# A change to a kernel

A Trainium2 kernel in Tile. Each change is traced through the code before it is run; then its result is given, and at the end why.

## The inputs

The reference program's inputs, by name, type and shape:

~~~text
r_seq: int32 [1024, 50]
r_lengths: int32 [1024]
L0_rec_emb_table: float32 [100001, 128]
L0_rec_gamma: float32 [128]
L0_rec_beta: float32 [128]
~~~

## The kernel

This version passes the check below.

~~~python
from contextlib import ExitStack
import numpy as np
import concourse.bacc as bacc
import concourse.bass as bass
import concourse.tile as tile
from concourse import mybir
from concourse._compat import with_exitstack
from concourse.bass_utils import run_bass_kernel_spmd
from concourse.masks import make_identity
F32 = mybir.dt.float32
BF16 = mybir.dt.bfloat16
F32R = mybir.dt.float32r
I32 = mybir.dt.int32
U32 = mybir.dt.uint32
U8 = mybir.dt.uint8
AF = mybir.ActivationFunctionType
ALU = mybir.AluOpType
P = 128
BN_EPS = 1e-5
V_TH = 1.0
HALF = 1024
KQ = HALF // P
BANK = 512
GROUP = 6
AHEAD = 6
ONLY = 5
TWICE = 2
ASIDE = 2
SHIFT = TWICE + ASIDE
FURTHER = {5: 1, 6: 2}
BY_SYNC = (12, 22, 31, 40, 49)
AT_ONCE = 32
EARLY = 2
SPARED = 120
PICKED = range(42, 97, 3)
TURN = 17
WIDTHS = 4 * [2] + 4 * [3] + 13 * [6]
NARROW, MIDDLE = 4, 8
@with_exitstack
def rec_kernel(
    ctx: ExitStack,
    tc: tile.TileContext,
    seq: bass.AP,
    lengths: bass.AP,
    table: bass.AP,
    gamma: bass.AP,
    beta: bass.AP,
    out: bass.AP,
):
    nc = tc.nc
    B, T = seq.shape
    N, D = table.shape
    NB = B // P
    outs = out.rearrange("(p n) c -> n p c", n=NB)
    assert D == P and B == HALF and T <= P // 2
    ctx.enter_context(tc.manual_schedule())
    const = ctx.enter_context(tc.tile_pool(name="const", bufs=1))
    embp = ctx.enter_context(tc.tile_pool(name="embT", bufs=1))
    rowp = ctx.enter_context(tc.tile_pool(name="rows", bufs=1))
    beside = ExitStack()
    asidep = beside.enter_context(tc.tile_pool(name="aside", bufs=1))
    countA = const.tile([P, P], F32R, tag="countA", name="countA")
    held_rows = const.tile([P, BANK], F32, tag="countB", name="held_rows")
    ids = const.tile([P, B - BANK - P], F32, tag="countC", name="ids")
    ident = const.tile([P, P], F32, tag="ident", name="ident")
    picks = const.tile([P, len(PICKED)], I32, tag="picks", name="picks")
    ends = const.tile([P - SPARED, len(PICKED[::2])], I32, tag="ends", name="ends")
    turned_by = const.tile([TURN, 2], F32, tag="turned_by", name="turned_by")
    parts = -(-N // HALF)
    assert sum(WIDTHS) == parts
    held = AHEAD * GROUP + SHIFT
    rows = {}
    split = {}
    free = []
    def pair(i):
        free.append([embp.tile([P, HALF], F32R, tag=f"{x}{i}", name=f"{x}_{i}") for x in ("hi", "lo")])
    def size(q):
        return min(HALF, N - q * HALF)
    def deep(q):
        return -(-size(q) // KQ)
    def group(g):
        at = g if g < AHEAD else AHEAD - 2 + g % 2
        r = rowp.tile([P, GROUP, HALF], F32, tag=f"rows{at}", name=f"rows_{g}")
        for k in range(GROUP):
            rows[g * GROUP + SHIFT + k if g else k + ASIDE * (k >= TWICE)] = r[:, k, :]
        return r
    runs = table[: N // KQ * KQ, :].rearrange("(n k) d -> n (k d)", k=KQ)
    def turn_by(m):
        nc.gpsimd.indirect_dma_start(
            out=turned_by[:m, :],
            out_offset=None,
            in_=table.rearrange("n (k d) -> (n k) d", d=2),
            in_offset=bass.IndirectOffsetOnAxis(ap=picks[:m, 0:1].bitcast(U32), axis=0),
        )
    def rows_of(r, which, j):
        nc.gpsimd.indirect_dma_start(
            out=r,
            out_offset=None,
            in_=runs,
            in_offset=bass.IndirectOffsetOnAxis(ap=which[: r.shape[0], j : j + 1].bitcast(U32), axis=0),
        )
    def pick(r, q, engine):
        j = PICKED.index(q)
        rows_of(r[:SPARED, :], picks, j)
        if j % 2:
            engine.dma_start(out=r[SPARED:, :], in_=runs[q * P + SPARED : (q + 1) * P, :])
            turn_by(TURN)
        else:
            turn_by(4)
            rows_of(r[SPARED:, :], ends, j // 2)
            turn_by(5)
    def fetch(r, k, q, n):
        engine = nc.sync if q < held else nc.scalar
        n = min(n, parts - q)
        whole = n - (size(q + n - 1) < HALF)
        wide = whole - (whole == n and q + whole - 1 in PICKED)
        if wide:
            engine.dma_start(
                out=r[:, k : k + wide, :],
                in_=table[q * HALF : (q + wide) * HALF, :].rearrange("(q p k) d -> p q (k d)", p=P, k=KQ),
            )
        if wide < whole:
            pick(r[:, k + wide, :], q + wide, engine)
        if whole < n:
            full, rest = divmod(size(parts - 1), KQ)
            c1 = (parts - 1) * HALF
            r = r[:, k + whole, :]
            if rest:
                at = full - full % 32
                nc.vector.memset(r[at : at + 32, :], 0.0)
                engine.dma_start(
                    out=r[full : full + 1, : rest * D],
                    in_=table[c1 + full * KQ : N, :].rearrange("(o k) d -> o (k d)", o=1),
                )
            if full:
                engine.dma_start(
                    out=r[:full, :],
                    in_=table[c1 : c1 + full * KQ, :].rearrange("(p k) d -> p (k d)", k=KQ),
                )
    def turned(q, pt):
        r = rows.pop(q)
        if q == 0:
            nc.vector.memset(r[0:1, :D], 0.0)
        pw = deep(q)
        for k0 in range(0, HALF, P):
            nc.tensor.transpose(pt[:, k0 : k0 + pw], r[:pw, k0 : k0 + D], ident[:pw, :pw])
    def views(q, pt, hi, lo):
        pw = deep(q)
        return (
            pt.rearrange("d (k p) -> d p k", k=KQ)[:, :pw, :],
            hi[:, : pw * KQ].rearrange("d (p k) -> d p k", k=KQ),
            lo[:, : pw * KQ].rearrange("d (p k) -> d p k", k=KQ),
        )
    def prepare(q, pt):
        turned(q, pt)
        split[q] = hi, lo = free.pop(0)
        vp, vh, vl = views(q, pt, hi, lo)
        nc.scalar.copy(vh, vp)
        nc.vector.tensor_tensor(vl, vp, vh.bitcast(F32), ALU.subtract)
    def product(po, q, n, k0, kw):
        kw += kw % 2
        for j, part in enumerate(split[q]):
            nc.tensor.matmul(
                po[:, :kw],
                lhsT=counts[n],
                rhs=part[:, k0 : k0 + kw],
                start=j == 0,
                stop=j == 1,
            )
    def store(n, c0, o):
        nc.sync.dma_start(out=outs[n, :, c0 : c0 + o.shape[1]], in_=o)
    with ExitStack() as ph:
        once = ph.enter_context(tc.tile_pool(name="once", bufs=1))
        lp = ph.enter_context(tc.tile_pool(name="lif", bufs=1))
        sp = ph.enter_context(tc.tile_pool(name="stats", bufs=3))
        up = ph.enter_context(tc.tile_pool(name="uF", bufs=1))
        gp = ph.enter_context(tc.tile_pool(name="gather", bufs=2))
        accp = ph.enter_context(tc.tile_pool(name="acc", bufs=1, space=bass.MemoryType.PSUM))
        vp = ph.enter_context(tc.tile_pool(name="v", bufs=1, space=bass.MemoryType.PSUM))
        idx = once.tile([P, NB, T], I32, tag="idx", name="idx")
        nc.sync.dma_start(out=idx, in_=seq.rearrange("(p n) t -> p n t", n=NB))
        len_i = once.tile([P, NB], I32, tag="len_i", name="len_i")
        nc.sync.dma_start(out=len_i, in_=lengths.rearrange("(p n) -> p n", n=NB))
        r0 = once.tile([P, D], F32, tag="r0", name="r0")
        nc.sync.dma_start(out=r0, in_=table[0:1, :].to_broadcast([P, D]))
        gb = once.tile([P, 2], F32, tag="gb", name="gb")
        nc.sync.dma_start(out=gb[:, 0:1], in_=gamma.rearrange("(d o) -> d o", o=1))
        nc.sync.dma_start(out=gb[:, 1:2], in_=beta.rearrange("(d o) -> d o", o=1))
        first = group(0)
        fetch(first, 0, 0, TWICE)
        spare = asidep.tile([P, ASIDE, HALF], F32, tag="aside", name="spare")
        for k in range(ASIDE):
            rows[TWICE + k] = spare[:, k, :]
        fetch(spare, 0, TWICE, ASIDE)
        fetch(first, TWICE, SHIFT, GROUP - TWICE)
        for g in range(1, EARLY):
            fetch(group(g), 0, g * GROUP + SHIFT, GROUP)
        es = {}
        def gather(t):
            es[t] = gp.tile([P, B], F32, tag="e", name=f"e_{t}")
            for n in range(NB - (t in BY_SYNC)):
                nc.gpsimd.indirect_dma_start(
                    out=es[t][:, n * P : (n + 1) * P],
                    out_offset=None,
                    in_=table,
                    in_offset=bass.IndirectOffsetOnAxis(ap=idx[:, n, t : t + 1].bitcast(U32), axis=0),
                )
        byte_rows = table.rearrange("n d -> (n d)").bitcast(U8)
        row_bytes = 4 * D
        starts = ids[:T, :P].bitcast(I32)
        regs = [nc.sync.alloc_register(f"row{k}") for k in range(AT_ONCE)]
        singles = {}
        def fetch_singles(i):
            t = BY_SYNC[i]
            rows_of = held_rows[:, i % (BANK // P) * P :][:, :P]
            singles[t] = rows_of
            for p0 in range(0, P, AT_ONCE):
                nc.sync.load(regs, starts[t : t + 1, p0 : p0 + AT_ONCE])
                for k, reg in enumerate(regs):
                    at = nc.sync.snap(reg, donate=True, min_val=0, max_val=(N - 1) * row_bytes)
                    nc.sync.dma_start(
                        out=rows_of[p0 + k : p0 + k + 1, :].bitcast(U8),
                        in_=byte_rows[bass.ds(at, row_bytes)].rearrange("(o b) -> o b", o=1),
                    )
        make_identity(nc, ident)
        isz = up.tile([P, NB, P], F32, tag="uF", name="isz")
        rb = up.tile([P, NB, P], F32, tag="uF", name="rb")
        gather(0)
        last_ids = ids[:, P : P + T]
        nc.vector.tensor_copy(last_ids, idx[:, NB - 1, :])
        ips = vp.tile([P, B], F32, tag="v0", name="ips")
        nc.tensor.transpose(ips[:T, :P], last_ids, ident)
        nc.vector.tensor_scalar_mul(starts, ips[:T, :P], float(row_bytes))
        fetch_singles(0)
        nc.vector.memset(isz, 0.0)
        for u in (0, P // 2):
            nc.vector.tensor_single_scalar(isz[:, :, u : u + T], idx, 0.0, ALU.is_equal)
        zps = vp.tile([P, B], F32, tag="v1", name="zps")
        for n in range(NB):
            nc.tensor.transpose(zps[:, n * P : (n + 1) * P], isz[:, n, :], ident)
        zT = once.tile([P, B], F32R, tag="zT", name="zT")
        nc.scalar.copy(zT, zps)
        r0hi = once.tile([P, D], F32R, tag="r0hi", name="r0hi")
        nc.scalar.copy(r0hi, r0)
        r0n = once.tile([P, D], F32, tag="r0n", name="r0n")
        nc.vector.tensor_scalar_mul(r0n, r0hi.bitcast(F32), -1.0)
        up2 = slice(P // 2, P)
        nc.vector.tensor_tensor(r0n[up2, :], r0hi[up2, :].bitcast(F32), r0[up2, :], ALU.subtract)
        sel = once.tile([P, P // 2], F32, tag="sel", name="sel")
        nc.vector.tensor_tensor(sel, ident[:, : P // 2], ident[:, P // 2 :], ALU.add)
        rl = once.tile([P, NB], F32, tag="rl", name="rl")
        nc.vector.tensor_copy(rl, len_i)
        nc.vector.reciprocal(rl, rl)
        nc.vector.tensor_copy(rb, rl.unsqueeze(2).to_broadcast([P, NB, P]))
        rps = vp.tile([P, B], F32, tag="v0", name="rps")
        for n in range(NB):
            nc.tensor.transpose(rps[:, n * P : (n + 1) * P], rb[:, n, :], ident)
        rlen = once.tile([P, B], F32, tag="rlen", name="rlen")
        nc.vector.tensor_copy(rlen, rps)
        hgb = once.tile([P, 3], F32, tag="hgb", name="hgb")
        nc.vector.tensor_scalar_mul(hgb[:, 0:1], gb[:, 0:1], 0.25)
        nc.vector.tensor_scalar_mul(hgb[:, 2:3], gb[:, 0:1], 0.5)
        nc.vector.tensor_scalar_mul(hgb[:, 1:2], gb[:, 1:2], 0.5)
        beta2 = gb[:, 1:2]
        eps = once.tile([P, 1], F32, tag="eps", name="eps")
        nc.vector.memset(eps, BN_EPS)
        less = once.tile([P, 1], F32, tag="less", name="less")
        nc.vector.memset(less, -V_TH)
        count = once.tile([P, B], BF16, tag="count", name="count")
        nc.vector.memset(count, 0.0)
        negv = once.tile([P, B], F32, tag="negv", name="negv")
        nc.vector.memset(negv, 0.0)
        pre = [accp.tile([P, BANK], F32, tag=f"pre{h}", name=f"pre{h}") for h in range(B // BANK)]
        ls = once.tile([P, ONLY, D], F32R, tag="ls", name="ls")
        def only(t):
            k = t % ONLY
            if k == 0:
                n = min(ONLY, T - t)
                nc.vector.tensor_tensor(
                    ls[:, :n, :],
                    r0n.unsqueeze(1).to_broadcast([P, n, D]),
                    sel[:, t : t + n].unsqueeze(2).to_broadcast([P, n, D]),
                    ALU.mult,
                )
            return ls[:, k, :]
        def correct(t, l):
            for h in range(B // BANK):
                nc.tensor.matmul(
                    pre[h],
                    lhsT=l,
                    rhs=zT[:, h * BANK : (h + 1) * BANK],
                    start=t == 0,
                    stop=False,
                    skip_group_check=True,
                )
        def over(t, v):
            d = lp.tile([P, B], BF16, tag="d", name=f"d_{t}")
            nc.scalar.activation(d, v, AF.Identity, bias=less)
            return d
        def rest(d, v, cs):
            nc.vector.scalar_tensor_tensor(negv[:, cs], d[:, cs], 0.0, v[:, cs], ALU.is_ge, ALU.subtract)
        def spiked(out, cs, v):
            nc.vector.scalar_tensor_tensor(out, v, V_TH, count[:, cs], ALU.is_ge, ALU.add)
        whole = slice(0, B)
        halves = [slice(h * BANK, (h + 1) * BANK) for h in range(B // BANK)]
        pieceA, pieceB, pieceC = slice(0, P), slice(P, P + BANK), slice(P + BANK, B)
        warm = accp.tile([P, HALF], F32, tag="po0", name="warm")
        def keep_busy(tile, times):
            for k in range(times):
                nc.tensor.transpose(warm[:, k % KQ * P : (k % KQ + 1) * P], tile, ident)
        v = None
        correct(0, only(0))
        l = only(1)
        gather(1)
        for t in range(T):
            last = t == T - 1
            e = es.pop(t)
            uF = up.tile([P, B], F32, tag="uF", name=f"uF_{t}")
            bs = sp.tile([P, B // BANK, 6], F32, tag="bs", name=f"bs_{t}")
            for h, cs in enumerate(halves):
                for k in range(0, BANK, P):
                    nc.tensor.matmul(
                        pre[h][:, k : k + P],
                        lhsT=singles[t] if h * BANK + k + P == B and t in singles else e[:, h * BANK + k : h * BANK + k + P],
                        rhs=ident,
                        start=False,
                        stop=last,
                        is_transpose=True,
                        skip_group_check=True,
                    )
                    if last and h and k + P < BANK:
                        keep_busy(ident, KQ // 2)
                nc.vector.scalar_tensor_tensor(uF[:, cs], rlen[:, cs], 1.0 / (t + 1), pre[h], ALU.max, ALU.mult)
                nc.vector.bn_stats(bs[:, h, :], uF[:, cs])
            if t + 2 < T:
                gather(t + 2)
            if t in BY_SYNC[:-1]:
                fetch_singles(BY_SYNC.index(t) + 1)
                if t == BY_SYNC[-2]:
                    for g in range(EARLY, AHEAD):
                        fetch(group(g), 0, g * GROUP + SHIFT, GROUP)
            if not last:
                correct(t + 1, l)
            mv = sp.tile([P, 2], F32, tag="mv", name=f"mv_{t}")
            nc.vector.bn_aggr(mv, bs.rearrange("p h s -> p (h s)"))
            r = sp.tile([P, 1], F32, tag="r", name=f"r_{t}")
            nc.scalar.activation(r, mv[:, 1:2], AF.Sqrt, bias=eps)
            if last:
                centred = once.tile([P, P], F32, tag="r0hi", name="centred")
                nc.vector.tensor_scalar(centred, uF[:, :P], mv[:, 0:1], hgb[:, 2:3], ALU.subtract, ALU.mult)
                w = sp.tile([P, 1], F32, tag="w", name="w")
                nc.vector.tensor_scalar_add(w, mv[:, 1:2], BN_EPS)
            else:
                nc.scalar.activation(uF, uF, AF.Identity, bias=mv[:, 0:1], scale=-1.0)
            if t and not last:
                rest(d, v, whole)
            nc.vector.reciprocal(r, r)
            q = sp.tile([P, 1], F32, tag="q", name=f"q_{t}")
            a = sp.tile([P, 1], F32, tag="a", name=f"a_{t}")
            if last:
                nc.vector.tensor_scalar(q, w, r, r, ALU.mult, ALU.mult)
                nc.vector.scalar_tensor_tensor(q, q, 3.0, r, ALU.subtract, ALU.mult)
                vA = once.tile([P, P], F32, tag="r0n", name="vA")
                nc.vector.scalar_tensor_tensor(vA, centred, q, near, ALU.mult, ALU.add)
                nc.vector.scalar_tensor_tensor(countA, vA, -2.0 * V_TH, count[:, pieceA], ALU.is_le, ALU.add)
                nc.vector.tensor_mul(a, q, hgb[:, 0:1])
            else:
                nc.vector.scalar_tensor_tensor(q, mv[:, 1:2], BN_EPS, r, ALU.add, ALU.mult)
                nc.vector.tensor_scalar(q, q, r, 3.0, ALU.mult, ALU.subtract)
                nc.vector.tensor_scalar(a, q, r, hgb[:, 0:1], ALU.mult, ALU.mult)
            def x(vt, cs):
                nc.scalar.activation(vt, uF[:, cs], AF.Identity, bias=hgb[:, 1:2], scale=a)
            def step(vt, cs):
                nc.vector.scalar_tensor_tensor(vt, negv[:, cs], -0.5, vt, ALU.mult, ALU.add)
            if not last:
                vt = vp.tile([P, B], F32, tag=f"v{(t + 1) % 2}", name=f"v_{t}")
                x(vt, whole)
                if t:
                    spiked(count, whole, v)
                step(vt, whole)
                v = vt
                if t == T - 2:
                    spiked(count, whole, v)
                    moved = once.tile([P, P], F32, tag="r0hi", name="moved")
                    nc.vector.tensor_scalar_add(moved, v[:, pieceA], beta2)
                    near = once.tile([P, P], F32, tag="r0", name="near")
                    nc.vector.scalar_tensor_tensor(near, v[:, pieceA], V_TH, moved, ALU.is_ge, ALU.subtract)
                d = over(t, v)
                if t + 2 < T:
                    l = only(t + 2)
                if t in (T - 8, T - 6):
                    q = (t - T + 8) // 2
                    pair(q)
                    prepare(q, vp.tile([P, HALF], F32, tag="v0", name=f"pt_{q}"))
                    if q == TWICE - 1:
                        for k in range(TWICE):
                            rows[GROUP + ASIDE + k] = first[:, k, :]
                        nc.sync.dma_start(
                            out=first[:, :TWICE, :],
                            in_=table[(GROUP + ASIDE) * HALF : (GROUP + SHIFT) * HALF, :].rearrange(
                                "(q p k) d -> p q (k d)", p=P, k=KQ
                            ),
                        )
        countB = const.tile([P, BANK], F32R, tag="countB", name="countB")
        countC = const.tile([P, B - BANK - P], F32R, tag="countC", name="countC")
        counts = [countA]
        counts += [countB[:, k : k + P] for k in range(0, BANK, P)]
        counts += [countC[:, k : k + P] for k in range(0, B - BANK - P, P)]
        keep_busy(near, 2 * KQ)
        for cs in (pieceB, pieceC):
            nc.scalar.activation(uF[:, cs], uF[:, cs], AF.Identity, bias=mv[:, 0:1], scale=-1.0)
        po0 = accp.tile([P, HALF], F32, tag="po0", name="po_0_0")
        po1 = vp.tile([P, HALF], F32, tag="v0", name="po_0_1")
        o0 = gp.tile([P, HALF], F32, tag="e", name="o_0_0")
        o1 = gp.tile([P, HALF], F32, tag="e", name="o_0_1")
        firsts = [(q, po, o, h, cs) for q, po, o in ((0, po0, o0), (1, po1, o1)) for h, cs in enumerate(halves)]
        for q, po, _, h, cs in firsts:
            product(po[:, cs], q, 0, h * BANK, BANK)
        def first_store(q, po, o, h, cs):
            if q and h:
                nc.vector.tensor_scalar_mul(o[:, cs], po[:, cs], 1.0 / T)
            else:
                nc.scalar.mul(o[:, cs], po[:, cs], 1.0 / T)
            store(0, q * HALF + h * BANK, o[:, cs])
        x(pre[1], pieceB)
        rest(d, v, pieceB)
        step(pre[1], pieceB)
        spiked(countB, pieceB, pre[1])
        rest(d, v, pieceC)
        for f in firsts:
            first_store(*f)
        vC = vp.tile([P, B - BANK - P], F32, tag="v1", name="vC")
        x(vC, pieceC)
        step(vC, pieceC)
        spiked(countC, pieceC, vC)
    nc.gpsimd.iota(picks, pattern=[[PICKED.step * P, len(PICKED)]], base=PICKED.start * P, channel_multiplier=1)
    nc.gpsimd.iota(
        ends,
        pattern=[[2 * PICKED.step * P, len(PICKED[::2])]],
        base=PICKED.start * P + SPARED,
        channel_multiplier=1,
    )
    turn_by(5)
    psum = ctx.enter_context(
        tc.tile_pool(name="psum", bufs=4, space=bass.MemoryType.PSUM, reuse_waits="tile")
    )
    opening = ExitStack()
    turn = 1
    blocks = 0
    q0 = 0
    to_split = WIDTHS[0]
    to_fetch = held
    third = None
    def places(at):
        t = rowp.tile([P, GROUP, HALF], F32R, tag=f"rows{at}", name=f"pairs_{at}")
        free.extend((t[:, k, :], t[:, k + 1, :]) for k in range(0, GROUP, 2))
    for c, W in enumerate(WIDTHS):
        if c in (0, NARROW, MIDDLE):
            opening.close()
            if c == NARROW:
                assert third in free
                free.remove(third)
                beside.close()
            where = opening if c < MIDDLE else ctx
            op = where.enter_context(tc.tile_pool(name="o", bufs=1, reuse_waits="tile"))
            if c == 0:
                turns = [(op, f"o{k}", 2) for k in range(4)]
            elif c == NARROW:
                turns = [(op, f"o{k}", 3) for k in (2, 0, 1)]
            else:
                fourth = op.tile([P, 4, HALF], F32R, tag="pairs", name="pairs")
                free.extend((fourth[:, k, :], fourth[:, k + 1, :]) for k in (0, 2))
                turns = [(rowp, "rows2", 6), (op, "o", 6), (rowp, "rows3", 6)]
            blocks = 0
        q1 = q0 + W
        q2 = q1 + (WIDTHS[c + 1] if c + 1 < len(WIDTHS) else 0)
        def ready():
            nonlocal to_split, third
            if to_split < q2 + FURTHER.get(c, 0) and free:
                prepare(to_split, psum.tile([P, HALF], F32, tag="ps", name=f"pt_{to_split}"))
                to_split += 1
                if to_split == SHIFT:
                    t = asidep.tile([P, ASIDE, HALF], F32R, tag="aside", name="third")
                    third = (t[:, 0, :], t[:, 1, :])
                    free.append(third)
                if to_split in (GROUP + SHIFT, 2 * GROUP + SHIFT):
                    places(to_split // GROUP - 1)
        blockwise = [(n, q) for n in range(1 if c == 0 else 0, NB) for q in range(q0, q1)]
        if c == 1:
            blockwise[: 2 * W] = [(n, q) for q in range(q0, q1) for n in range(2)]
        os = {}
        for n, q in blockwise:
            if n not in os:
                pool, tag, most = turns[blocks % len(turns)]
                blocks += 1
                os[n] = pool.tile([P, most * HALF], F32, tag=tag, name=f"o_{c}_{n}")
            o = os[n]
            h0 = (q - q0) * HALF
            hw = size(q)
            po = psum.tile([P, HALF], F32, tag="ps", name=f"po_{n}_{q}")
            for k0 in range(0, hw, BANK):
                product(po[:, k0 : k0 + BANK], q, n, k0, min(BANK, hw - k0))
            ending = n == NB - 1
            if ending and c == 0:
                free.append(split.pop(q))
                ready()
            if turn % 2 == 0:
                nc.vector.tensor_scalar_mul(o[:, h0 : h0 + hw], po[:, :hw], 1.0 / T)
            else:
                nc.scalar.mul(o[:, h0 : h0 + hw], po[:, :hw], 1.0 / T)
            if c or not ending:
                turn += 1
            if c == 0 and n in (1, 2):
                store(n, q * HALF, o[:, h0 : h0 + hw])
            if ending and c:
                free.append(split.pop(q))
                ready()
            if q + 1 < q1:
                continue
            if c or n > 2:
                store(n, q0 * HALF, o[:, : min(N, q1 * HALF) - q0 * HALF])
            if {0: 4, MIDDLE: 0}.get(c, 2) <= n < NB - 1:
                ready()
            if n in (1, 4) and c >= MIDDLE and to_fetch < parts:
                g, k = divmod(to_fetch - SHIFT, GROUP)
                if k or to_split >= (g - 1) * GROUP + SHIFT:
                    if k == 0:
                        r = group(g)
                    fetch(r, k, to_fetch, GROUP // 2)
                    to_fetch += GROUP // 2
        assert to_split >= q2
        q0 = q1
_INS = ["r_seq", "r_lengths", "L0_rec_emb_table", "L0_rec_gamma", "L0_rec_beta"]
def kernel(**inputs):
    nc = bacc.Bacc("TRN2", target_bir_lowering=False, num_devices=1)
    arrays, args = {}, []
    for name in _INS:
        a = np.ascontiguousarray(inputs[name])
        arrays[f"in_{name}"] = a
        args.append(nc.dram_tensor(f"in_{name}", a.shape, mybir.dt.from_np(a.dtype), kind="ExternalInput").ap())
    shape = (inputs["r_seq"].shape[0], inputs["L0_rec_emb_table"].shape[0])
    args.append(nc.dram_tensor("scores", shape, F32, kind="ExternalOutput").ap())
    with tile.TileContext(nc) as tc:
        rec_kernel(tc, *args)
    r = run_bass_kernel_spmd(nc, [arrays], core_ids=[0])
    return r.results[0]["scores"]
~~~

## The check

Each version is built for the chip and then run in the instruction-level simulator with its race detector on. The run must end, and the outputs must be finite and agree with the reference within bounds. A version can fail by a data race, a semaphore race, a deadlock, NaN or inf, wrong values, a read of memory that it has not written, or a refusal by the build. The simulator fills memory that was never written with NaN and refuses most reads of bytes that still belong to an earlier tile. Tile gives a tile its slot at its first write; tiles of one tag take their slots in the order in which the code first writes them, while other ready work may be reordered; a deadlock over slots is found when the kernel is built. The race detector takes semaphore waits and drains, with what follows from them, as order. Queue order serves between TensorE's matmuls and transposes, except in the row-tile case below; on another engine it does not order a compute instruction's write after an earlier compute instruction's read, whatever the distance. It also counts as data races, when nothing orders them, two engines on one PSUM bank and 32-partition quadrant, reads included; two matmuls from different row tiles of one tiling mode into one bank and quadrant; and two Pool instructions in which different Q7 cores both read or both write the same 16 partitions, the cores being counted from each operand's start partition. A wait on an engine's compute instruction covers its earlier compute instructions. Most reads of SBUF or PSUM bytes last written under another tensor's name are refused, padding included.

## Change 1, to the kernel above

~~~diff
--- before.py
+++ after.py
@@ -25,14 +25,16 @@
 AHEAD = 6
 ONLY = 5
 TWICE = 2
-ASIDE = 2
+ASIDE = 3
 SHIFT = TWICE + ASIDE
+EMPTIED = {ASIDE + 4: (0, 2), ASIDE + 6: (0, 4), ASIDE + 8: (0, 0)}
+EMPTIED.update((GROUP + SHIFT + k + 2, (1, k)) for k in (0, 2, 4))
 FURTHER = {5: 1, 6: 2}
 BY_SYNC = (12, 22, 31, 40, 49)
 AT_ONCE = 32
 EARLY = 2
 SPARED = 120
-PICKED = range(42, 97, 3)
+PICKED = range(43, 95, 3)
 TURN = 17
 WIDTHS = 4 * [2] + 4 * [3] + 13 * [6]
 NARROW, MIDDLE = 4, 8
@@ -70,6 +72,7 @@
     assert sum(WIDTHS) == parts
     held = AHEAD * GROUP + SHIFT
     rows = {}
+    groups = {}
     split = {}
     free = []
     def pair(i):
@@ -80,7 +83,7 @@
         return -(-size(q) // KQ)
     def group(g):
         at = g if g < AHEAD else AHEAD - 2 + g % 2
-        r = rowp.tile([P, GROUP, HALF], F32, tag=f"rows{at}", name=f"rows_{g}")
+        groups[g] = r = rowp.tile([P, GROUP, HALF], F32, tag=f"rows{at}", name=f"rows_{g}")
         for k in range(GROUP):
             rows[g * GROUP + SHIFT + k if g else k + ASIDE * (k >= TWICE)] = r[:, k, :]
         return r
@@ -151,9 +154,12 @@
             hi[:, : pw * KQ].rearrange("d (p k) -> d p k", k=KQ),
             lo[:, : pw * KQ].rearrange("d (p k) -> d p k", k=KQ),
         )
+    third = None
+    def place_for(q):
+        return next((i for i, p in enumerate(free) if q < NARROW * WIDTHS[0] or p is not third), None)
     def prepare(q, pt):
         turned(q, pt)
-        split[q] = hi, lo = free.pop(0)
+        split[q] = hi, lo = free.pop(place_for(q))
         vp, vh, vl = views(q, pt, hi, lo)
         nc.scalar.copy(vh, vp)
         nc.vector.tensor_tensor(vl, vp, vh.bitcast(F32), ALU.subtract)
@@ -173,7 +179,6 @@
         once = ph.enter_context(tc.tile_pool(name="once", bufs=1))
         lp = ph.enter_context(tc.tile_pool(name="lif", bufs=1))
         sp = ph.enter_context(tc.tile_pool(name="stats", bufs=3))
-        up = ph.enter_context(tc.tile_pool(name="uF", bufs=1))
         gp = ph.enter_context(tc.tile_pool(name="gather", bufs=2))
         accp = ph.enter_context(tc.tile_pool(name="acc", bufs=1, space=bass.MemoryType.PSUM))
         vp = ph.enter_context(tc.tile_pool(name="v", bufs=1, space=bass.MemoryType.PSUM))
@@ -188,10 +193,14 @@
         nc.sync.dma_start(out=gb[:, 1:2], in_=beta.rearrange("(d o) -> d o", o=1))
         first = group(0)
         fetch(first, 0, 0, TWICE)
-        spare = asidep.tile([P, ASIDE, HALF], F32, tag="aside", name="spare")
-        for k in range(ASIDE):
+        spare = asidep.tile([P, ASIDE - 1, HALF], F32, tag="aside", name="spare")
+        shared = asidep.tile([P, 2, HALF], F32, tag="shared", name="shared")
+        for k in range(ASIDE - 1):
             rows[TWICE + k] = spare[:, k, :]
-        fetch(spare, 0, TWICE, ASIDE)
+        rows[SHIFT - 1] = shared[:, 0, :]
+        rlen = shared[:, 1, :]
+        fetch(spare, 0, TWICE, ASIDE - 1)
+        fetch(shared, 0, SHIFT - 1, 1)
         fetch(first, TWICE, SHIFT, GROUP - TWICE)
         for g in range(1, EARLY):
             fetch(group(g), 0, g * GROUP + SHIFT, GROUP)
@@ -223,8 +232,8 @@
                         in_=byte_rows[bass.ds(at, row_bytes)].rearrange("(o b) -> o b", o=1),
                     )
         make_identity(nc, ident)
-        isz = up.tile([P, NB, P], F32, tag="uF", name="isz")
-        rb = up.tile([P, NB, P], F32, tag="uF", name="rb")
+        isz = once.tile([P, NB, P], F32, tag="negv", name="isz")
+        rb = once.tile([P, NB, P], F32, tag="negv", name="rb")
         gather(0)
         last_ids = ids[:, P : P + T]
         nc.vector.tensor_copy(last_ids, idx[:, NB - 1, :])
@@ -255,7 +264,6 @@
         rps = vp.tile([P, B], F32, tag="v0", name="rps")
         for n in range(NB):
             nc.tensor.transpose(rps[:, n * P : (n + 1) * P], rb[:, n, :], ident)
-        rlen = once.tile([P, B], F32, tag="rlen", name="rlen")
         nc.vector.tensor_copy(rlen, rps)
         hgb = once.tile([P, 3], F32, tag="hgb", name="hgb")
         nc.vector.tensor_scalar_mul(hgb[:, 0:1], gb[:, 0:1], 0.25)
@@ -315,7 +323,7 @@
         for t in range(T):
             last = t == T - 1
             e = es.pop(t)
-            uF = up.tile([P, B], F32, tag="uF", name=f"uF_{t}")
+            uF = e
             bs = sp.tile([P, B // BANK, 6], F32, tag="bs", name=f"bs_{t}")
             for h, cs in enumerate(halves):
                 for k in range(0, BANK, P):
@@ -332,8 +340,6 @@
                         keep_busy(ident, KQ // 2)
                 nc.vector.scalar_tensor_tensor(uF[:, cs], rlen[:, cs], 1.0 / (t + 1), pre[h], ALU.max, ALU.mult)
                 nc.vector.bn_stats(bs[:, h, :], uF[:, cs])
-            if t + 2 < T:
-                gather(t + 2)
             if t in BY_SYNC[:-1]:
                 fetch_singles(BY_SYNC.index(t) + 1)
                 if t == BY_SYNC[-2]:
@@ -375,6 +381,8 @@
             if not last:
                 vt = vp.tile([P, B], F32, tag=f"v{(t + 1) % 2}", name=f"v_{t}")
                 x(vt, whole)
+                if t + 2 < T:
+                    gather(t + 2)
                 if t:
                     spiked(count, whole, v)
                 step(vt, whole)
@@ -412,7 +420,7 @@
         po0 = accp.tile([P, HALF], F32, tag="po0", name="po_0_0")
         po1 = vp.tile([P, HALF], F32, tag="v0", name="po_0_1")
         o0 = gp.tile([P, HALF], F32, tag="e", name="o_0_0")
-        o1 = gp.tile([P, HALF], F32, tag="e", name="o_0_1")
+        o1 = once.tile([P, HALF], F32, tag="zT", name="o_0_1")
         firsts = [(q, po, o, h, cs) for q, po, o in ((0, po0, o0), (1, po1, o1)) for h, cs in enumerate(halves)]
         for q, po, _, h, cs in firsts:
             product(po[:, cs], q, 0, h * BANK, BANK)
@@ -450,21 +458,17 @@
     q0 = 0
     to_split = WIDTHS[0]
     to_fetch = held
-    third = None
-    def places(at):
-        t = rowp.tile([P, GROUP, HALF], F32R, tag=f"rows{at}", name=f"pairs_{at}")
-        free.extend((t[:, k, :], t[:, k + 1, :]) for k in range(0, GROUP, 2))
     for c, W in enumerate(WIDTHS):
         if c in (0, NARROW, MIDDLE):
             opening.close()
             if c == NARROW:
-                assert third in free
-                free.remove(third)
+                assert any(p is third for p in free)
+                free[:] = [p for p in free if p is not third]
                 beside.close()
             where = opening if c < MIDDLE else ctx
             op = where.enter_context(tc.tile_pool(name="o", bufs=1, reuse_waits="tile"))
             if c == 0:
-                turns = [(op, f"o{k}", 2) for k in range(4)]
+                turns = [(op, f"o{k}", 2) for k in range(3)]
             elif c == NARROW:
                 turns = [(op, f"o{k}", 3) for k in (2, 0, 1)]
             else:
@@ -472,19 +476,23 @@
                 free.extend((fourth[:, k, :], fourth[:, k + 1, :]) for k in (0, 2))
                 turns = [(rowp, "rows2", 6), (op, "o", 6), (rowp, "rows3", 6)]
             blocks = 0
+        elif c == 2:
+            assert to_split >= SHIFT
+            turns.append((asidep, "shared", 2))
         q1 = q0 + W
         q2 = q1 + (WIDTHS[c + 1] if c + 1 < len(WIDTHS) else 0)
         def ready():
             nonlocal to_split, third
-            if to_split < q2 + FURTHER.get(c, 0) and free:
+            if to_split < q2 + FURTHER.get(c, 0) and place_for(to_split) is not None:
                 prepare(to_split, psum.tile([P, HALF], F32, tag="ps", name=f"pt_{to_split}"))
                 to_split += 1
-                if to_split == SHIFT:
-                    t = asidep.tile([P, ASIDE, HALF], F32R, tag="aside", name="third")
+                if to_split == SHIFT - 1:
+                    t = asidep.tile([P, ASIDE - 1, HALF], F32R, tag="aside", name="third")
                     third = (t[:, 0, :], t[:, 1, :])
                     free.append(third)
-                if to_split in (GROUP + SHIFT, 2 * GROUP + SHIFT):
-                    places(to_split // GROUP - 1)
+                if to_split in EMPTIED:
+                    g, k = EMPTIED[to_split]
+                    free.append([groups[g][:, k + j, :].bitcast(F32R) for j in range(2)])
         blockwise = [(n, q) for n in range(1 if c == 0 else 0, NB) for q in range(q0, q1)]
         if c == 1:
             blockwise[: 2 * W] = [(n, q) for q in range(q0, q1) for n in range(2)]
~~~

### Trace

1. The diff, hunk by hunk.
 - Constants: `ASIDE` 2→3, so `SHIFT` is 5 and `held` 41. `EMPTIED` is {7:(0,2), 9:(0,4), 11:(0,0), 13:(1,0), 15:(1,2), 17:(1,4)}. `PICKED` is range(43,95,3).
 - `groups` keeps each group's tile.
 - `place_for` picks an index in `free`; `prepare` uses it.
 - The `up` pool goes, and `uF = e`.
 - `spare` keeps rows 2 and 3. The new tile `shared` holds row 4 and `rlen`.
 - `isz` and `rb` move to tag `negv`; the separate `rlen` tile goes.
 - `gather(t + 2)` moves behind `x(vt, whole)`.
 - `o1` moves to tag `zT`.
 - `places` goes; `third` is matched by identity; three `o` tags in the opening; `shared` joins `turns` at c=2.
 - `third` is made at `to_split == SHIFT - 1`; pairs are appended by `EMPTIED` as F32R views of group tiles.

2. Fetch indices. `parts` = 8+12+78 = 98. Group 0 holds rows 0, 1 and `k + 3` = 5..8. Group g≥1 holds 6g+5..6g+10: group 1 is 11..16, group 2 is 17..22, group 3 is 23..28, group 5 ends at 40, so `held` = 41 fits. Late fetches start at 41, 44, ..., 95. Their third row is 43, 46, ..., 94, the 18 members of `PICKED`. At 95 the third row is 97, handled by the partial branch (or as a plain row if full). `ends` has 9 columns and j//2 reaches 8. Rows 9 and 10 are loaded into `first[:, :TWICE, :]` from `(GROUP + ASIDE) * HALF`. No index is missing.

3. Space. Phase one loses `uF` (4 KiB) and `rlen` (4 KiB) and gains `shared` (8 KiB). After it, `o` loses 8 KiB and aside gains 8 KiB. At NARROW both are closed for the 36 KiB pool. Net change is zero.

4. Does `uF = e` destroy gathered data? Half 0 is transposed before `uF[:, cs]` is written for half 0, and half 1 uses other columns. On `BY_SYNC` steps the last 128 columns are not gathered, but they are written as `uF` before any read. The later readers are bn_stats and the two activations. `gather(t + 2)` takes e_t's slot and is coded after `x(vt, whole)`, the last reader. At t = T-1 the tile e_{T-1} is still read by `x(pre[1], pieceB)` and `x(vC, pieceC)`; `o0` is the next tile of tag `e` and takes e_{T-2}'s slot, whose readers are earlier. With only one `e` tile now requested there, no cycle arises.

5. `o1` in tag `zT`: the last `zT` reader is `correct(T-1, l)`, coded at t = T-2, and `first_store` comes later. Tag `negv`: `isz` is read by its transposes before `rb` is written, and `rb` by its transposes after that. The memset of `negv` is coded after them. Each first write follows its predecessor's readers.

6. `shared`: row 4 comes by DMA and `rlen` by `nc.vector.tensor_copy(rlen, rps)`, under the same tile name. The last `rlen` read is at t = T-1. Row 4 is read by `prepare(4)`.

7. The split counter, c=0: free is empty until n=7, where places 0 and 1 come back; rows 2 and 3 are prepared, `to_split` = 4, and `third` takes the slot of `spare`, both of whose rows are read. c=1: n=2 prepares 4 into `third`, n=7 prepares 5, giving 6. c=2: the assertion 6 ≥ 5 holds and `shared` is free to be a block. n=2 prepares 6, giving 7, and group 0's k=2,3 (rows 5, 6) join free. n=3 prepares 7, giving 8. free ends as [third, pair0].

8. c=3, q2=11: n=2 prepares 8 into pair0 (`q < 8` is false, so `third` is skipped), giving 9 and (0,4), rows 7 and 8 read. n=3 prepares 9. n=4 finds only `third`. n=7 prepares 10, giving 11 and (0,0). `third` is in free at c=4, so the assertion holds and `beside.close()` follows its last product. Every pair appended so far is of rows already transposed.

9. c=4, q2=14: n=2,3,4 prepare 11, 12, 13, giving 14. c=5, limit 17+1=18: 14, 15, 16, 17, giving 18; (1,2) comes at 15 and (1,4) at 17, when rows 13..16 are read. c=6, limit 20+2=22: four pairs are free, so 18..21, giving 22. c=7, limit 26: three free pairs give 22, 23, 24, and the ending at n=7 gives 25, so `to_split` = 26 exactly. `FURTHER` has no entry for 7, and nothing goes beyond 26.

10. Are the F32R views of an F32 tile legal for matmul? The writers are `nc.scalar.copy(vh, vp)` and the subtract with F32R outputs. The Trainium skill does not say how the builder tests this; the printed lines show no refusal, so it stays a small doubt.

11. MIDDLE, c=8: `turns = [(rowp, "rows2", 6), (op, "o", 6), (rowp, "rows3", 6)]` and `blocks = 0`. Block n=0 takes rows2: group 2 is rows 17..22, all read at 26. Block n=1 takes `o`. Block n=2 takes rows3, the slot of group 3. Question: are rows 23..28 all transposed before block n=2's first write?

12. In c=8 `{0: 4, MIDDLE: 0}` allows `ready()` from n=0, once at each block's end. The end of n=0 prepares 26 (to 27), the end of n=1 prepares 27 (to 28). `os[2]` is then made and written at (2, 20) by `nc.scalar.mul` or `tensor_scalar_mul`. Row 28 = `groups[3][:, 5, :]` is still unread; its `turned(28, ...)` is coded only in the `ready()` at the end of block n=2, after six products and six evacuations. With SHIFT 4 group 3 was rows 22..27 and the same two calls sufficed, so the shift by one row breaks exactly this margin.

13. Can the order be rescued? `rowp` has bufs=1, so the new rows3 tile needs group 3 released, which depends on all its accessors, the transposes of row 28 included. Those stand on TensorE behind products (2,20)..(2,25). The `psum` pool has 4 buffers, and the evacuations that free them write the rows3 tile itself. They wait for the slot, the products behind them wait for PSUM, and the transposes wait behind the products and for their own `ps` tile, of the same tag and later in first-write order. The cycle is closed. `ready()` is also called on `ending`, but only at n=7, too late.

14. Remaining places: group(6) for tag rows4 is guarded by `to_split >= (g - 1) * GROUP + SHIFT`, which is 35 = end of group 4 (rows 29..34), so it is consistent with the new SHIFT. Only the rows2/rows3 hand-over lacks such a guard.

15. Weighing: the phase-one reuse closes, and the F32R view is only a doubt. The rows3 cycle follows from the counts on every schedule and is met when slots are allotted during the build. The forecast is a deadlock over the slot of rows3.

Verdict before the run: it deadlocks (chance of passing: 5 in 100).

### Result

The version deadlocked.

~~~text
DeadlockException: Deadlock detected!
Tile rows_6_5788 (needed by I-5792, InstDMACopy from kernel.py::99) is waiting for a slot of tag 'rows4' of pool 'rows' (bufs=1); all of that tag's slots are held by rows_4_3217.
Tile o_8_2_5293 (needed by I-5299, InstActivation from kernel.py::518) is waiting for a slot of tag 'rows3' of pool 'rows' (bufs=1); all of that tag's slots are held by rows_3_3215.
Tile po_2_24_5318 (needed by I-5319, InstMatmult from kernel.py::169) is waiting for a slot of tag 'ps' of pool 'psum' (bufs=4); all of that tag's slots are held by po_2_20_5294, po_2_21_5300, po_2_22_5306, po_2_23_5312.
If the tiles on a line above must be live at the same time, raise bufs= for their tag or give some of them another tag.
  line 551, in kernel: with tile.TileContext(nc) as tc:
~~~

## Trying a fix

Steps 12 and 13 found this: `o_8_2` waits for `rows_3` through unread row 28, and `po_2_24` for the four held `ps` slots. `rows_6`, waiting for `rows_4`, comes later in the code. One extra split at c=7 restores the margin without changing the tile order.

~~~diff
--- before.py
+++ after.py
@@ -30,5 +30,5 @@
 EMPTIED = {ASIDE + 4: (0, 2), ASIDE + 6: (0, 4), ASIDE + 8: (0, 0)}
 EMPTIED.update((GROUP + SHIFT + k + 2, (1, k)) for k in (0, 2, 4))
-FURTHER = {5: 1, 6: 2}
+FURTHER = {5: 1, 6: 2, 7: 1}
 BY_SYNC = (12, 22, 31, 40, 49)
 AT_ONCE = 32
~~~

At c=7 the limit becomes 27. Product (7, 18) returns a pair, so 26 is split there; c=8 then splits 27 and 28 before `o_8_2`. Seven of eight pairs are live entering c=8, and `fourth` makes three free, enough for 27, 28 and 29; two endings reach 32. Later guards at 35 and 41 are met in their n=4 blocks. No space is added. A race in the phase-one reuse or a fault in the F32R views could still show. Chance of passing: 84 in 100.

The patched version was refused by the build.

~~~text
DOES NOT COMPILE: [INTERNAL_ERROR] [NCC_INLA001] Unhandled exception with message: === BIR verification failed ===
Reason: Instruction output is consumed by FP32r matmult I-4243 but is not rounded to FP32r
Instruction: I-104
Opcode: DMACopy
Instruction Source: (DMACopy: I-104)Source Kernel "kernel:"File "kernel.py",line 121
Output index: 0
Argument AP:
Access Pattern: [[6144,128],[1024,2],[1,1024]]
Offset: 0
Memory Location: {rows_0_103}@SB<0,37696>(128x24576)#Internal DebugInfo: <rows_0_103||[128, 6, 1024]>
[cut]
~~~

### A second try, on top of the first

The slot deadlock is gone; the build now refuses a second fault that it hid. FP32r matmult I-4243 consumes bytes of `rows_0_103`, where DMACopy I-104 wrote two unrounded rows at offset 0. The change brought this in with `groups[g][:, k + j, :].bitcast(F32R)`; its group 1 views share the slip. Step 10 had left it as a doubt. The cut hides the rest. F32R pairs need tiles of their own, as `places` made. Calling it at `to_split` 11 is too late: 8 and 9 fill both lasting pairs and `third` is barred, so 10 has no place. But `turned(10)` is the last read of `rows_0`, so new pairs can come between it and the split. The same holds for 16 and `rows_1`.

~~~diff
--- before.py
+++ after.py
@@ -28,6 +28,5 @@
 ASIDE = 3
 SHIFT = TWICE + ASIDE
-EMPTIED = {ASIDE + 4: (0, 2), ASIDE + 6: (0, 4), ASIDE + 8: (0, 0)}
-EMPTIED.update((GROUP + SHIFT + k + 2, (1, k)) for k in (0, 2, 4))
+EMPTIED = {GROUP + SHIFT - 1: 0, 2 * GROUP + SHIFT - 1: 1}
 FURTHER = {5: 1, 6: 2, 7: 1}
 BY_SYNC = (12, 22, 31, 40, 49)
@@ -73,5 +72,4 @@
     held = AHEAD * GROUP + SHIFT
     rows = {}
-    groups = {}
     split = {}
     free = []
@@ -84,5 +82,5 @@
     def group(g):
         at = g if g < AHEAD else AHEAD - 2 + g % 2
-        groups[g] = r = rowp.tile([P, GROUP, HALF], F32, tag=f"rows{at}", name=f"rows_{g}")
+        r = rowp.tile([P, GROUP, HALF], F32, tag=f"rows{at}", name=f"rows_{g}")
         for k in range(GROUP):
             rows[g * GROUP + SHIFT + k if g else k + ASIDE * (k >= TWICE)] = r[:, k, :]
@@ -158,6 +156,11 @@
     def place_for(q):
         return next((i for i, p in enumerate(free) if q < NARROW * WIDTHS[0] or p is not third), None)
+    def places(at):
+        t = rowp.tile([P, GROUP, HALF], F32R, tag=f"rows{at}", name=f"pairs_{at}")
+        free.extend((t[:, k, :], t[:, k + 1, :]) for k in range(0, GROUP, 2))
     def prepare(q, pt):
         turned(q, pt)
+        if q in EMPTIED:
+            places(EMPTIED[q])
         split[q] = hi, lo = free.pop(place_for(q))
         vp, vh, vl = views(q, pt, hi, lo)
@@ -484,5 +487,5 @@
         def ready():
             nonlocal to_split, third
-            if to_split < q2 + FURTHER.get(c, 0) and place_for(to_split) is not None:
+            if to_split < q2 + FURTHER.get(c, 0) and (to_split in EMPTIED or place_for(to_split) is not None):
                 prepare(to_split, psum.tile([P, HALF], F32, tag="ps", name=f"pt_{to_split}"))
                 to_split += 1
@@ -491,7 +494,4 @@
                     third = (t[:, 0, :], t[:, 1, :])
                     free.append(third)
-                if to_split in EMPTIED:
-                    g, k = EMPTIED[to_split]
-                    free.append([groups[g][:, k + j, :].bitcast(F32R) for j in range(2)])
         blockwise = [(n, q) for n in range(1 if c == 0 else 0, NB) for q in range(q0, q1)]
         if c == 1:
~~~

Rows 8 and 9 take the two lasting pairs in c=3; 10 then splits at (7, 7) into `pairs_0`, leaving `third` free for c=4. There 13 comes at (7, 8). In c=5, 14 and 15 use the two free pairs, 16 opens `pairs_1` and 17 follows, so `to_split` is again 18 and c=6 onwards keeps its counts. Both new tiles reuse their tags' bytes, so no space is added. The phase-one reuse remains unrun and is the main risk. Chance of passing: 83 in 100.

The patched version passed the check.

The run confirms both tries together, and with them the phase-one reuse; the first try alone was refused, the second was not run alone, and the patched version was not run on a chip. The first try does change the order among the tiles of tag `ps`: `pt_26` moves from block 0 of c = 8 to c = 7, and `pt_27`, `pt_28` and `pt_29` each move one block earlier in c = 8. The second try's account of the refusal is also too simple. `prepare` fills each view with F32R outputs before any product reads it, so the matmul does not read the rows that the DMA left; the build named the earlier DMA into the same tile all the same. The extra split cures the slot cycle. The F32R tiles reuse the same bytes under names of their own and meet the build's check; no run shows that the views would have given wrong values. It gives up the change's stepwise return of places, such as `(0, 2)` at 7: each group's three now come at once, behind its last transpose. A second `ready()` call within blocks 0 and 1 of c = 8 could mend the slot cycle instead; this was not tried.

## Why change 1 failed

With bufs=1, every access of a tag's old tile must be able to finish without waiting for the new tile's first write; the code and the deadlock message give this. Before the change, `SHIFT` = 4 ended group 3 at row 27, which two `ready()` calls covered; row 28 needs a third, coded behind writes that wait for the slot.

The second rule comes from the build: an instruction output that it counts as consumed by an FP32r matmul must be rounded to FP32r. A `bitcast` rounds nothing, and the later rounded writes of `prepare` did not keep the build from counting the DMA into the same tile. Before the change, `places` made separate F32R tiles, filled by `prepare`.

On a chip. The build stops while the instructions are being ordered, so no program exists and nothing reaches a chip.

The trace in hindsight. The forecast of a deadlock was right, by the true cause. Step 12 decided it, on the count of 26 from step 9; step 13 closed the cycle. The recount gives 98 parts, 18 picked rows, and 8, 11, 14, 18, 22 and 26 as `to_split` after c = 2 to 7 in the failing version. Step 4 is incomplete: "The later readers are bn_stats and the two activations" omits `centred`, which reads `uF[:, :P]` at the last step; the slot finding stands. The doubt of step 10 was justified: its list of writers leaves out the DMAs that fill the same tiles, and once the deadlock was gone, the build refused the version with the views, and the patched version, with F32R tiles in their stead, passed.

To carry over. When a constant shifts which rows a tile holds, recount for every later tile of the same tag with bufs=1 how many rows are prepared before its first write, including tags reused as output blocks without a guard. Keep F32R matmul operands out of a tile that a plain F32 DMA fills, even where rounded writes replace its data before the matmul.
